# A change to a kernel

A Trainium2 kernel in raw Bass. Each change is traced through the code before it is run; then its result is given, and at the end why.

## The inputs

From the reference program:

~~~python
kernel_name = 'mk_adj_resnorm_d4_adj_r2_64a9f6'
~~~

The reference program's inputs, by name, type and shape:

~~~text
x: float32 [64, 128, 128]
adj: int32 [64, 128, 128]
nodemask: float32 [64, 128]
L0_gnn_W_fwd: float32 [128, 128]
L0_gnn_W_bwd: float32 [128, 128]
L0_gnn_W_loop: float32 [128, 128]
L0_gnn_Wg_fwd: float32 [128, 128]
L0_gnn_Wg_bwd: float32 [128, 128]
L0_gnn_Wg_loop: float32 [128, 128]
L0_gnn_b_fwd: float32 [39, 128]
L0_gnn_b_bwd: float32 [39, 128]
L0_gnn_b_loop: float32 [1, 128]
L0_gnn_bg_fwd: float32 [39, 128]
L0_gnn_bg_bwd: float32 [39, 128]
L0_gnn_bg_loop: float32 [1, 128]
L1_gnn_W: float32 [128, 128]
L1_gnn_a_1: float32 [128, 1]
L1_gnn_a_2: float32 [128, 1]
L1_gnn_a_12: float32 [128, 128]
L1_gnn_W_1: float32 [128, 128]
L1_gnn_W_2: float32 [128, 128]
L2_gnn_Wq: float32 [128, 128]
L2_gnn_bq: float32 [128]
L2_gnn_Wk: float32 [128, 128]
L2_gnn_bk: float32 [128]
L2_gnn_Wv: float32 [128, 128]
L2_gnn_bv: float32 [128]
L2_gnn_Wo: float32 [128, 128]
L2_gnn_bo: float32 [128]
L3_gnn_W: float32 [128, 128]
L3_gnn_a: float32 [32]
~~~

## The kernel

This version passes the check below. Parts that the changes do not touch are left out, as marked.

~~~python
from contextlib import ExitStack
import concourse.bass as bass
from concourse import mybir
F32 = mybir.dt.float32
BF16 = mybir.dt.bfloat16
I32 = mybir.dt.int32
ALU = mybir.AluOpType
ACT = mybir.ActivationFunctionType
AX = mybir.AxisListType
GRAPHS, N, D = 64, 128, 128
LAYERS = 4
G = 4
BATCHES = GRAPHS // G
W = G * D
HEADS = 8
HD = D // HEADS
HP = 32
HQ = 4
# ... lines 19 to 23 left out
def need(eng, sem, value):
    if not isinstance(value, int) or value > 0:
        eng.wait_ge(sem, value)
def need_or(eng, sem, value, before, count):
    if isinstance(value, int) and value <= 0:
# ... lines 29 to 35 stand in the diff
    return not isinstance(b, int) or 0 <= b < BATCHES
def every_batch(eng, body, before=False, after=0):
    for b in range(-1 if before else 0, BATCHES + after):
        body(b, b % 2, b // 2)
def later_layers(layer1, layer2, layer3):
    for t in range(BATCHES + 1):
        layer1(t)
    for t in range(-4, 0):
        layer2(t)
    for t in range(3):
        layer1(BATCHES + 1 + t)
        layer2(t)
    two_layers(layer2, layer3)
# ... lines 49 to 56 stand in the diff
    with ctx:
        def sb(name, shape, dt=F32):
            return ctx.enter_context(nc.sbuf_tensor(name, shape, dt))
        sems = {}
        def sem(name):
            if name not in sems:
                sems[name] = ctx.enter_context(nc.semaphore(name))
            return sems[name]
# ... lines 65 to 67 left out
        bank = [pair[i // 2][:, i % 2 * 512:i % 2 * 512 + 512] for i in range(8)]
        def cols(i, n=D):
            return slice(i * n, i * n + n)
        identf = sb("identf", [128, 128])
        identb = sb("identb", [128, 128], BF16)
        center = sb("center", [128, 128])
        headmask = sb("headmask", [128, HEADS])
        sel1 = sb("sel1", [128, HEADS * 128], BF16)
        sel2 = sb("sel2", [128, HEADS * 128], BF16)
# ... lines 77 to 96 left out
        bo3 = sb("bo3", [128, W], BF16)
# ... lines 98 to 113 left out
        wh_w = sb("wh_w", [128, D + 2 * HEADS])
        X = sb("X", [128, GRAPHS * D])
        mask1 = sb("mask1", [128, GRAPHS * N], BF16)
        mask2 = sb("mask2", [128, GRAPHS * N], BF16)
# ... lines 118 to 123 left out
        xT = [sb(f"xT{s}", [128, W]) for s in range(2)]
        yb = [sb(f"yb{s}", [128, W]) for s in range(4)]
# ... lines 126 to 128 left out
        loopm = [sb(f"loopm{s}", [128, W]) for s in range(2)]
        hg = [sb(f"hg{s}", [128, 2 * W]) for s in range(2)]
        vals = [sb(f"vals{s}", [128, W]) for s in range(2)]
        work = [sb(f"work{s}", [128, 2 * W]) for s in range(2)]
        uT = [hg[s][:, 0:W] for s in range(2)]
        y2 = [hg[s][:, W:2 * W] for s in range(2)]
        small_t = vals
        lk = [work[s][:, 0:W] for s in range(2)]
        e1 = loopm
        pT1 = [work[s][:, W:2 * W] for s in range(2)]
        elu = [sb(f"elu{s}", [128, W]) for s in range(2)]
        xw1 = [sb(f"xw1{s}", [128, W]) for s in range(2)]
        z1 = [sb(f"z1{s}", [128, W]) for s in range(2)]
# ... lines 142 to 146 left out
        arena = sb("arena", [128, 16 * W])
        adj = arena[:].bitcast(I32)
        P2 = [arena[:, cols(i, 2 * W)] for i in range(3)]
        pT2 = [arena[:, cols(3 + i, 2 * W)] for i in range(2)]
        kk = [arena[:, cols(5 + i, 2 * W)] for i in range(2)]
        on = [arena[:, cols(14 + i, W)] for i in range(2)]
        onT = y2[0]
        t3 = kk
        vx = [sb(f"vx{s}", [128, G * HEADS * HP]) for s in range(2)]
        nmx2 = [sb(f"nmx2{i}", [128, HEADS]) for i in range(2)]
        rd3 = [sb(f"rd3{i}", [128, HEADS]) for i in range(2)]
        oT = [sb(f"oT{i}", [128, 2 * N]) for i in range(2)]
        eT = [sb(f"eT{s}", [128, W], BF16) for s in range(2)]
        ep = sb("ep", [128, G * 128], BF16)
        block = ctx.enter_context(nc.Block())
        def v3(ap, a):
            return ap.rearrange("p (a c) -> p a c", a=a)
        def x_of(b):
            return X[:, bass.ts(b, W)]
        def adj_of(b):
            return adj[:, bass.ts(b, W)]
# ... lines 168 to 186 stand in the diff
            return len(prep) - 1
        add(hg_w["loop"][:, 0:D], nat["L0_gnn_W_loop"])
        p = add(gT["loop"][:], nat["L0_gnn_Wg_loop"])
        add(hg_w["loop"][:, D:2 * D], nat["L0_gnn_W_loop"], gT["loop"][:], p)
        first = len(prep)
# ... lines 192 to 209 left out
        def prep_copies(eng, copy, steps):
            for i in steps:
                dst = prep[i][0]
                eng.wait_ge(sem("prep_mm"), i + 1)
                copy(dst, bank[4 + i % 4][:, 0:dst.shape[-1]]).then_inc(sem("prep"), 1)
# ... lines 215 to 225 left out
        ga = sb("ga", [128, N], I32)[:]
# ... lines 227 to 234 left out
        def if_general(eng, body):
            eng.wait_ge(sem("flag_set"), 1)
            value = eng.value_load(flag[0:1, 0:1], min_val=0, max_val=1)
            with eng.If(value > 0):
                eng.wait_ge(sem("L0_norm_done"), BATCHES)
                body(eng)
                eng.wait_ge(sem("G_again"), 16 * BATCHES)
# ... lines 242 to 250 left out
        def general_sync(sp):
            def body(sp):
                def bias(r):
                    sp.wait_ge(sem("G_hg"), GRAPHS * (r + 1))
# ... lines 255 to 271 left out
                sp.wait_ge(sem("G_kept"), 16 * GRAPHS)
                for b in range(BATCHES):
                    sp.dma_start(v3(adj_of(b), G), t["adj"][bass.ts(b, G)].rearrange("g n m -> n g m")).then_inc(sem("G_again"), 16)
# ... lines 275 to 280 left out
        def general_dve(dve):
            def body(dve):
# ... lines 283 to 285 left out
                def bias(r):
                    dve.wait_ge(sem("G_onehot"), GRAPHS * (r + 1))
                    dve.wait_ge(sem("G_bias"), 64 * (r + 1))
                    nc.vector.tensor_scalar(rel[:], rel[:], 1.0, None, ALU.add).then_inc(sem("G_rel"), 1)
                def step(i, g, loop, r):
# ... lines 291 to 297 left out
                    nc.vector.tensor_scalar(onehot[:, N:2 * N], gaf, rel[:], None, ALU.is_equal).then_inc(sem("G_onehot"), 1)
# ... lines 299 to 332 left out
        def l3_weights(dve):
# ... lines 334 to 342 left out
            for part in range(3):
                at = slice(32 * part, 32 * part + 1)
                dve.wait_ge(sem("bo_set"), 2 + 2 * part)
                nc.vector.tensor_copy(bo_part[:], bo2[:]).then_inc(sem("bo_set"), 1)
                dve.wait_ge(sem("bo_set"), 3 + 2 * part)
                nc.vector.tensor_copy(v3(bo3[at, :], G), bo_part[at, :].unsqueeze(1).broadcast_to([1, G, D]))
                nc.vector.tensor_tensor(bo2[:], bo2[:], bo_part[:], ALU.subtract).then_inc(sem("bo_set"), 1)
# ... lines 350 to 355 left out
            nc.vector.tensor_reduce(a3_sum[:], v3(a3_prod[:], 2 * HEADS), AX.X, ALU.add).then_inc(sem("dve_set"), 1)
# ... lines 357 to 367 left out
        def general_pe(pe):
            pe.wait_ge(sem("top_set"), 1)
            nc.tensor.transpose(bank[7][0:1, 0:128], topmost[:], identf[:]).then_inc(sem("top_mm"), 1)
            def body(pe):
                def step(i, g, loop, r):
                    mm = nc.tensor.matmul
# ... lines 374 to 378 left out
                    if loop:
                        mm(bank[2][:, 0:2 * D], gxT, hg_w["loop"][:], start=True, stop=True).then_inc(sem("G_hg_mm"), 1)
                    else:
                        mm(bank[2][:, 0:2 * D], gxT, hg_w["fwd"][:], start=True, stop=True)
                        mm(bank[2][:, 2 * D:4 * D], gxT, hg_w["bwd"][:], start=True, stop=True).then_inc(sem("G_hg_mm"), 1)
                    pe.wait_ge(sem("G_vals"), i + 1)
                    if loop:
                        mm(bank[3][:, 0:D], onehot[:, N:2 * N], gvals[:, 0:D], start=True, stop=True).then_inc(sem("G_z_mm"), 1)
                    else:
                        mm(bank[3][:, 0:D], onehot[:, 0:N], gvals[:, 0:D], start=True, stop=False)
                        mm(bank[3][:, 0:D], onehot[:, N:2 * N], gvals[:, D:2 * D], start=False, stop=True).then_inc(sem("G_z_mm"), 1)
                general_steps(pe, step)
            if_general(pe, body)
        def general_pool(pool):
            def body(pool):
                def norm(g):
# ... lines 395 to 398 left out
                    nc.gpsimd.tensor_scalar(xg[:], yb[0][:, 0:D], gln[:, 0:1], gln[:, 2:3], ALU.add, ALU.mult)\
                      .then_inc(sem("G_norm"), 1)
                norm(0)
                with pool.Fori(1, GRAPHS) as g:
# ... lines 403 to 405 left out
        def _(sp):
            for b in range(BATCHES):
                sp.dma_start(v3(x_of(b), G), t["x"][bass.ts(b, G)].rearrange("g n d -> n g d"))\
                  .then_inc(sem(f"x_loaded{b}"), 16)
                sp.dma_start(v3(adj_of(b), G), t["adj"][bass.ts(b, G)].rearrange("g n m -> n g m"))\
                  .then_inc(sem(f"adj_loaded{b}"), 16)
            general_sync(sp)
            for b in range(BATCHES):
                sp.wait_ge(sem("L3_norm_done"), b + 1)
                sp.dma_start(out[bass.ts(b, G)].rearrange("g n d -> n g d"), v3(x_of(b), G)).then_inc(sem("stored"), 16)
            sp.wait_ge(sem("stored"), 16 * BATCHES)
        def norm_pow(pool, L, b, s, turn):
            pool.wait_ge(sem(f"L{L}_stats_done"), b + 1)
            nc.gpsimd.tensor_tensor(ln[s][:, 2 * G:3 * G], ln[s][:, G:2 * G], neghalf[:], ALU.pow)
            pool.drain()
        def norm_scale(L, b, s, graphs):
            for g in graphs:
                last = nc.gpsimd.tensor_scalar(x_of(b)[:, cols(g)], y_of(L, b)[:, cols(g)], ln[s][:, g:g + 1],
                                               ln[s][:, 2 * G + g:2 * G + g + 1], ALU.add, ALU.mult)
            if g == G - 1:
                last.then_inc(sem(f"L{L}_norm_done"), 1)
        def norm_pool(pool, L, b, s, turn):
            norm_pow(pool, L, b, s, turn)
# ... lines 429 to 436 stand in the diff
                    dve.wait_ge(sem(f"L{L - 1}_norm_done"), BATCHES - 1 + b)
            else:
                dve.wait_ge(sem(f"L{L}_norm_done"), b - 1)
        def stats_nodes(dve, L, b, s, graphs):
            dve.wait_ge(sem(f"L{L}_y_done"), b + 1)
            for g in graphs:
                nc.vector.bn_stats(bn[s][:, cols(g, 6)], y_of(L, b)[:, cols(g)])
        def stats_done(dve, L, s):
# ... lines 445 to 448 left out
            m = v3(mv[s][:], G)
            nc.vector.tensor_scalar(ln[s][:, 0:G], m[:, :, 0], -1.0, None, ALU.mult)
            nc.vector.tensor_scalar(ln[s][:, G:2 * G], m[:, :, 1], EPS, None, ALU.add)\
              .then_inc(sem(f"L{L}_stats_done"), 1)
        def stats_dve(dve, L, b, s):
            stats_nodes(dve, L, b, s, range(G))
            stats_done(dve, L, s)
        @block.gpsimd
        def _(pool):
# ... lines 458 to 461 left out
            nc.gpsimd.memset(sel1[:], 0.0)
            nc.gpsimd.memset(sel2[:], 0.0)
# ... lines 464 to 474 left out
            nc.gpsimd.tensor_copy(identb[:], identf[:]).then_inc(sem("ident"), 1)
            select(headmask[:], [[-HD, HEADS]], 0, ALU.is_ge, 0.0)
            select(headmask[:], [[HD, HEADS]], HD - 1, ALU.is_ge, 0.0, -1)
            for part in range(3):
                select(sel2[:].rearrange("p (h c) -> p h c", h=HEADS), [[-1, HEADS], [0, 128]], -32 * part)
                select(sel1[:].rearrange("p (h c) -> p h c", h=HEADS), [[-1, HEADS], [0, 128]], -32 * part - HEADS)
# ... lines 481 to 483 left out
            nc.gpsimd.memset(ep[:], 0.0).then_inc(sem("pool_ready"), 1)
            every_batch(pool, lambda b, s, turn: norm_pool(pool, 0, b, s, turn))
            general_pool(pool)
            def layer1(t):
# ... lines 488 to 491 left out
                if real(b):
                    p = v3(lk[b % 2], G)
                    pool.wait_ge(sem("L1_max"), b + 1)
                    nc.gpsimd.tensor_tensor(p, p, nm1[b % 2][:].unsqueeze(2).broadcast_to([128, G, N]), ALU.add)\
                      .then_inc(sem("L1_less_max"), 1)
                b = t - 3
                if real(b):
                    pool.wait_ge(sem("L1_elu"), b + 1)
                    nc.gpsimd.tensor_tensor(yb[b % 2][:], elu[b % 2][:], x_of(b), ALU.add)\
# ... lines 501 to 504 left out
            def layer2(t):
                if graph(t):
                    pool.wait_ge(sem("L2_max"), t + 1)
                    nc.gpsimd.tensor_tensor(v3(P2[t % 3], HEADS), v3(P2[t % 3], HEADS),
                                            nmx2[t % 2][:].unsqueeze(2).broadcast_to([128, HEADS, N]), ALU.add)\
                      .then_inc(sem("L2_less_max"), 1)
                b, j = t // G - 3, t % G
                if j == 3 and real(b):
                    norm_pow(pool, 2, b, b % 2, b // 2)
                    norm_scale(2, b, b % 2, (0, 1))
                if j == 0 and real(b - 1):
                    norm_scale(2, b - 1, (b - 1) % 2, (2, 3))
# ... lines 517 to 523 stand in the diff
                b, j = t // G, t % G
                if j == 0 and real(b - 2):
                    pool.wait_ge(sem("L3_on"), G * (b - 1))
                    y = y_of(3, b - 2)
                    nc.gpsimd.tensor_tensor(y[:], y[:], x_of(b - 2), ALU.add).then_inc(sem("L3_y_done"), 1)
# ... lines 529 to 533 left out
            later_layers(layer1, layer2, layer3)
        @block.scalar
        def _(act):
# ... lines 537 to 544 left out
            loads += [(a_cols[:, 0:1], col(t["L1_gnn_a_1"])), (a_cols[:, 1:2], col(t["L1_gnn_a_2"])),
# ... lines 546 to 548 left out
                      (a3_row[:], row(t["L3_gnn_a"], 2 * HD))]
            sems["n_params"] = 16 * len(loads)
            act.wait_ge(sem("pool_set"), 1)
            def layer0(b, s, turn):
                if real(b + 1):
                    act.wait_ge(sem("L0_xT_mm"), b + 2)
                    need(act, sem("L0_hg_mm"), b)
                    nc.scalar.copy(xT[1 - s][:], bank[0]).then_inc(sem("L0_xT"), 1)
# ... lines 557 to 573 left out
            nc.scalar.mul(qk_bias[:, 2:3], qk_bias[:, 0:1], HD ** -0.5).then_inc(sem("bq_scaled"), 1)
            prep_copies(act, nc.scalar.copy, range(first, len(prep)))
            general_act(act)
            def layer1(t):
# ... lines 578 to 598 left out
                if real(t):
# ... lines 600 to 603 left out
                    nc.scalar.copy(xT[t % 2][0:D - 1, :], bank[0][0:D - 1, :]).then_inc(sem("L1_xT"), 1)
                b = t - 2
                if real(b):
                    act.wait_ge(sem("L1_pT_mm"), b + 1)
                    need(act, sem("L1_z_mm"), b - 1)
                    nc.scalar.copy(pT1[b % 2], bank[4]).then_inc(sem("L1_pT"), 1)
# ... lines 610 to 614 left out
                if real(b):
# ... lines 616 to 619 left out
                    for i in range(2):
                        nc.scalar.copy(v3(y2x[s][:], G)[:, 2 * i:2 * i + 2, 0:D], v3(bank[3 + 2 * i], 2)[:, :, cols(1)])
                    for i in range(2):
                        last = nc.scalar.activation(v3(xw1[s][:, cols(i, 2 * D)], 2), v3(bank[3 + 2 * i], 2)[:, :, cols(0)],
                                                    ACT.Identity, bias=minus_one[:])
                    last.then_inc(sem("L1_xw"), 1)
            def layer2(t):
                b, j = t // G, t % G
                if j == 1 and real(b + 1):
# ... lines 629 to 634 stand in the diff
                    nc.scalar.copy(vx[b % 2][:].rearrange("p (a c) -> p a c", c=HP)[:, :, 0:HD],
                                   v3(bank[7], G * HEADS)).then_inc(sem("L2_v"), 1)
                if j == 2 and real(b + 1):
                    act.wait_ge(sem("L2_k_mm"), b + 2)
                    need(act, sem("L2_s_mm"), G * b)
                    if b == -1:
                        act.wait_ge(sem("kmask_set"), 2)
                        act.wait_ge(sem("mask2_made"), BATCHES)
                    k = kk[(b + 1) % 2].rearrange("p (g e n) -> p e g n", g=G, e=2)
                    for e in range(2):
                        last = nc.scalar.activation(k[:, e], v3(first_k(b), G), ACT.Identity, bias=bk2[:, e:e + 1],
                                                    scale=evenodd[:, e:e + 1])
                    last.then_inc(sem("L2_k"), 1)
                if j == 3 and real(b + 1):
                    act.wait_ge(sem("L2_q_mm"), b + 2)
                    need(act, sem("L2_s_mm"), G * b)
                    nc.scalar.activation(qT[(b + 1) % 2], first_q(b), ACT.Identity, bias=qk_bias[:, 2:3],
                                         scale=HD ** -0.5).then_inc(sem("L2_q"), 1)
# ... lines 653 to 659 stand in the diff
                    nc.scalar.activation(p, p, ACT.Exp).then_inc(sem("L2_exp"), 1)
                if graph(t - 2):
                    act.wait_ge(sem("L2_pT_mm"), t - 1)
                    need(act, sem("L2_pv_mm"), t - 3)
                    nc.scalar.copy(pT2[t % 2], pair[2]).then_inc(sem("L2_pT"), 1)
            def layer3(t):
                g = t - 4
                if graph(g):
                    act.wait_ge(sem("L3_pT_mm"), g + 1)
# ... lines 669 to 683 stand in the diff
                    nc.scalar.mul(t3[t % 2], pair[t % 2], ALPHA).then_inc(sem("L3_scaled"), 1)
                if graph(g):
# ... lines 686 to 701 stand in the diff
                nc.vector.memset(vx[s][:], 0.0)
            nc.vector.memset(bias3[:], 0.0).then_inc(sem("dve_set"), 1)
            dve.wait_ge(sem("dve_set"), 1)
            for s in range(2):
                nc.vector.memset(vx[s][:].rearrange("p (a c) -> p a c", c=HP)[:, :, HD:HD + 1], 1.0)
            prep_copies(dve, nc.vector.tensor_copy, range(first))
            dve.wait_ge(sem("L0_params"), 64)
            rest = hg_bias
            for part in range(3):
                row = slice(32 * part, 32 * part + 1)
                nc.vector.tensor_copy(bias_part[:], rest[:]).then_inc(sem("bias_split"), 1)
                dve.wait_ge(sem("bias_split"), 2 * part + 1)
                for i in range(2):
                    nc.vector.tensor_copy(bias3[row, cols(i, 2 * D)], bias_part[row, :])
                nc.vector.tensor_tensor(bias_rest[:], rest[:], bias_part[:], ALU.subtract).then_inc(sem("bias_split"), 1)
                dve.wait_ge(sem("bias_split"), 2 * part + 2)
                rest = bias_rest
            def layer0(b, s, turn):
                if real(b):
# ... lines 721 to 723 left out
                    nc.vector.tensor_scalar(mask1[:, bass.ts(b, W)], adj_of(b), 0.0, MASKED, ALU.is_le, ALU.mult)
                    dve.wait_ge(sem("L0_gate"), b + 1)
                    for i in range(2):
                        last = nc.vector.tensor_tensor(v3(vals[s][:, cols(i, 2 * D)], 2), v3(bank[1 + 3 * s + i], 4)[:, 0:4:2, :],
                                                       v3(hg[s][:, cols(i, 2 * D)], 2), ALU.mult)
                    last.then_inc(sem("L0_vals"), 1)
                if real(b - 1):
                    dve.wait_ge(sem("L0_z_mm"), b)
                    y_slot_free(dve, 0, b - 1)
                    nc.vector.scalar_tensor_tensor(yb[1 - s][:], bank[3], 0.0, x_of(b - 1), ALU.max, ALU.add)\
# ... lines 734 to 736 left out
            for s in range(2):
                nc.vector.memset(v3(y2x[s][:], G)[:, :, D:D + 1], 1.0)
                nc.vector.memset(xT[s][96:128, :], 1.0).then_inc(sem("ones_row"), 1)
            dve.wait_ge(sem("L0_top"), BATCHES)
# ... lines 741 to 744 left out
            def layer1(t):
                if real(t):
                    nc.vector.tensor_scalar(mask2[:, bass.ts(t, W)], adj_of(t), 0.0, MASKED, ALU.is_equal, ALU.mult)\
# ... lines 748 to 752 left out
                if real(b):
# ... lines 754 to 758 left out
                    nc.vector.tensor_reduce(nm1[s][:], v3(lk[s], G), AX.X, ALU.max, negate=True).then_inc(sem("L1_max"), 1)
# ... lines 760 to 766 left out
                if real(b):
                    s = b % 2
                    dve.wait_ge(sem("L1_z_mm"), b + 1)
                    nc.vector.reciprocal(rd1[s][:].rearrange("p (i g) -> p i g", i=2), v3(pair[3], 2)[:, :, D:2 * D + 2:D + 1])\
# ... lines 771 to 776 left out
            def layer2(t):
                b, j = t // G, t % G
                if graph(t):
                    p = P2[t % 3].rearrange("p (s e n) -> p s e n", s=4, e=2)
                    s = quad[:].rearrange("p (s e n) -> p s e n", s=4, e=4)[:, :, 0:2]
                    dve.wait_ge(sem("L2_s_mm"), t + 1)
# ... lines 783 to 788 stand in the diff
                    dve.wait_ge(sem("L2_masked"), t + 1)
                    need(dve, sem("L2_less_max"), t - 1)
                    nc.vector.tensor_reduce(nmx2[t % 2][:], v3(P2[t % 3], HEADS), AX.X, ALU.max, negate=True)\
                      .then_inc(sem("L2_max"), 1)
                g = t - 4
                if graph(g):
                    o = bank[7][:, 0:2 * N].rearrange("p (h c) -> p h c", h=HEADS)
                    dve.wait_ge(sem("L2_out_mm"), g + 1)
                    nc.vector.reciprocal(rd3[g % 2][:], o[:, :, HD]).then_inc(sem("L2_rden"), 1)
                    if g % G == 0:
                        need(dve, sem("L2_onT_mm"), g // G - 1)
                    dve.wait_ge(sem("L2_rden"), g + 1)
                    nc.vector.tensor_tensor(v3(on[g // G % 2][:, cols(g % G)], HEADS), o[:, :, 0:HD],
                                            rd3[g % 2][:].unsqueeze(2).broadcast_to([128, HEADS, HD]), ALU.mult)\
                      .then_inc(sem("L2_on"), 1)
                if j < 2 and real(b - 3):
                    stats_nodes(dve, 2, b - 3, (b - 3) % 2, (2 * j, 2 * j + 1))
                last = b - 2 == BATCHES - 1
                if j == (0 if last else 2) and real(b - 2):
                    dve.wait_ge(sem("L2_onT_mm"), b - 1)
                    need(dve, sem("L2_o_mm"), b - 2)
                    nc.vector.tensor_copy(onT, out_bank(b - 2)).then_inc(sem("L2_onT"), 1)
                if j == (1 if last else 3) and real(b - 2):
                    dve.wait_ge(sem("L2_o_mm"), b - 1)
                    y_slot_free(dve, 2, b - 2)
                    nc.vector.tensor_tensor(yb[b % 2][:], out_bank(b - 2), x_of(b - 2), ALU.add).then_inc(sem("L2_y_done"), 1)
            def layer3(t):
                g = t - 5
                o = bank[7][:, 2 * N:4 * N].rearrange("p (h c) -> p h c", h=HEADS)
                if graph(g):
# ... lines 819 to 821 left out
                    nc.vector.reciprocal(rd3[g % 2][:], o[:, :, HD]).then_inc(sem("L3_rden"), 1)
                    dve.wait_ge(sem("L3_rden"), g + 1)
                    nc.vector.tensor_tensor(v3(y_of(3, g // G)[:, cols(g % G)], HEADS), o[:, :, 0:HD],
# ... lines 825 to 844 stand in the diff
                if j == 3 and real(b - 2):
                    stats_done(dve, 3, b % 2)
                if graph(t - 1):
                    dve.wait_ge(sem("L3_leaky"), t)
                    need(dve, sem("L3_less_max"), t - 2)
                    nc.vector.tensor_reduce(nmx2[(t - 1) % 2][:], v3(p, HEADS), AX.X, ALU.max, negate=True)\
# ... lines 851 to 853 left out
            later_layers(layer1, layer2, layer3)
        @block.tensor
        def _(pe):
            mm = nc.tensor.matmul
            pe.wait_ge(sem("ident"), 1)
            pe.wait_ge(sem("L0_params"), 64)
            prep_pe(pe, range(first))
            def transposes(dst, src, n):
                for i in range(n):
                    last = nc.tensor.transpose(dst[:, cols(i)], src[:, cols(i)], identf[:])
                return last
            def layer0(b, s, turn):
                if real(b):
# ... lines 867 to 870 left out
                    for i in range(2):
                        mm(bank[1 + 3 * s + i], ones[:], bias3[:], start=True, stop=False)
                        for g in range(2):
                            last = mm(bank[1 + 3 * s + i][:, cols(g, 2 * D)], xT[s][:, cols(2 * i + g)], hg_w["loop"][:],
                                      start=False, stop=g == 1)
                    last.then_inc(sem("L0_hg_mm"), 1)
                if real(b + 1):
                    pe.wait_ge(sem(f"x_loaded{b + 1}"), 16)
                    need(pe, sem("L0_xT"), b + 1)
                    transposes(bank[0], x_of(b + 1), G).then_inc(sem("L0_xT_mm"), 1)
# ... lines 881 to 889 left out
            prep_pe(pe, range(first, len(prep)))
            general_pe(pe)
            def layer1(t):
                b = t - 1
                if real(b):
# ... lines 895 to 897 left out
                    mm(bank[1], bil[:], xT[s][:], start=True, stop=True).then_inc(sem("L1_u_mm"), 1)
                    need(pe, sem("L1_leaky"), b)
                    mm(bank[2], identb[:], mask1[:, bass.ts(b, W)], start=True, stop=False)
                if real(t):
                    pe.wait_ge(sem("L0_norm_done"), t + 1)
                    need(pe, sem("L1_xT"), t)
                    transposes(bank[0], x_of(t), G).then_inc(sem("L1_xT_mm"), 1)
                if real(b):
                    pe.wait_ge(sem("L1_uT"), b + 1)
                    for g in range(G):
                        last = mm(bank[2][:, cols(g)], uT[s][:, cols(g)], xT[s][:, cols(g)], start=False, stop=g == G - 1)
# ... lines 909 to 915 left out
                if real(b):
                    need_or(pe, sem("L1_xw"), b, sem("L0_y_done"), BATCHES)
                    for g in range(G):
                        last = mm(bank[3 + 2 * (g // 2)][:, cols(g % 2, 2 * D)], xT[s][:, cols(g)], w12c[:], start=True, stop=True)
                    last.then_inc(sem("L1_xw_mm"), 1)
                b = t - 2
                if real(b):
                    pe.wait_ge(sem("L1_pT"), b + 1)
                    pe.wait_ge(sem("L1_xw"), b + 1)
                    need(pe, sem("L1_z"), b)
# ... lines 926 to 937 stand in the diff
                pe.wait_ge(sem("L2_onT"), b + 1)
                if b == 0:
                    pe.wait_ge(sem("bo_set"), 8)
                mm(out_bank(b), ones[:], bo3[:], start=True, stop=False)
                for g in range(G):
                    last = mm(out_bank(b)[:, cols(g)], onT[:, cols(g)], oT_w[:], start=False, stop=g == G - 1)
                last.then_inc(sem("L2_o_mm"), 1)
            def layer2(t):
                b, j = t // G, t % G
                s = b % 2
                if graph(t):
                    if j == 0:
                        pe.wait_ge(sem("L2_k"), b + 1)
                        pe.wait_ge(sem("L2_q"), b + 1)
                    need(pe, sem("L2_masked"), t)
                    for i in range(4):
# ... lines 954 to 959 stand in the diff
                        last = mm(bank[7][:, cols(g)], xT[s][:, cols(g)], vT_w[:], start=True, stop=True)
                    last.then_inc(sem("L2_v_mm"), 1)
                if j == 2 and real(b + 1):
                    pe.wait_ge(sem("L2_xT"), b + 2)
                    need(pe, sem("L2_v"), b + 1)
                    need(pe, sem("L2_on"), t - 4)
                    mm(first_k(b), kT_w[:], xT[1 - s][:], start=True, stop=True).then_inc(sem("L2_k_mm"), 1)
                if j == 3 and real(b - 2) and b - 2 < BATCHES - 2:
                    back(b - 2)
                if j == 3 and real(b + 1):
                    pe.wait_ge(sem("L2_k"), b + 2)
                    if b < 0:
# ... lines 972 to 977 stand in the diff
                    need(pe, sem("L2_oT"), g)
                    if j == 0:
# ... lines 980 to 991 stand in the diff
                if graph(t - 2):
                    pe.wait_ge(sem("L2_exp"), t - 1)
                    need(pe, sem("L2_pT"), t - 2)
                    for i in range(2):
                        last = transposes(bank[4 + i], P2[(t - 2) % 3][:, cols(i, W)], HQ)
                    last.then_inc(sem("L2_pT_mm"), 1)
                g = t - 4
                if graph(g):
                    pe.wait_ge(sem("L2_oT"), g + 1)
                    need(pe, sem("L2_on"), g)
                    if j == 1 and real(b):
                        pe.wait_ge(sem("L2_v"), b + 1)
                    if j == 2 and real(b + 1):
# ... lines 1005 to 1010 stand in the diff
                    if b == 0:
                        pe.wait_ge(sem("L1_z"), BATCHES)
# ... lines 1013 to 1018 stand in the diff
                    need(pe, sem("L2_oT"), min(t - 2, GRAPHS))
                    project_out(b - 2)
# ... lines 1021 to 1043 stand in the diff
                    need(pe, sem("L3_on"), g)
                    if g % G == 0:
                        pe.wait_ge(sem("L3_v"), g // G + 1)
                    for h in range(HEADS):
                        last = mm(bank[7][HP * (h % 4):HP * (h % 4) + HP, cols(h // 4)],
                                  vx[g // G % 2][:, cols(HEADS * (g % G) + h, HP)], pT2[g % 2][:, cols(h)],
                                  start=True, stop=True)
# ... lines 1051 to 1084 stand in the diff
            later_layers(layer1, layer2, layer3)
def kernel(**inputs):
    import numpy as np
    import concourse.bacc as bacc
# ... lines 1089 to 1095 left out
    out = nc.dram_tensor("out", (GRAPHS, N, D), F32, kind="ExternalOutput").ap()
# ... lines 1097 to 1099 left out
~~~

## The check

Each version is built for the chip and then run in the instruction-level simulator with its race detector on. The run must end, and the outputs must be finite and agree with the reference within bounds. A version can fail by a data race, a semaphore race, a deadlock, NaN or inf, wrong values, a read of memory that it has not written, or a refusal by the build. The simulator fills memory that was never written with NaN and refuses most reads of bytes that still belong to an earlier tile.

## Change 1, to the kernel above

~~~diff
--- before.py
+++ after.py
@@ -29,7 +29,8 @@
         eng.wait_ge(before, count)
     else:
         eng.wait_ge(sem, value)
-AHEAD, BEHIND = 5, 13
+AHEAD, BEHIND = 4, 13
+LAP = 6
 def graph(t):
     return 0 <= t < GRAPHS
 def real(b):
@@ -49,8 +50,8 @@
 def two_layers(layer2, layer3):
     for t in range(3, GRAPHS):
         layer2(t)
-    for t in range(-AHEAD, GRAPHS + BEHIND):
-        layer2(GRAPHS + AHEAD + t)
+    for t in range(GRAPHS + BEHIND):
+        layer2(GRAPHS + t)
         layer3(t)
 def build(nc, t, out):
     ctx = ExitStack()
@@ -168,19 +169,21 @@
         def heads_of(mask, b, g):
             return mask[:, bass.ts(G * b + g, N)].unsqueeze(1).broadcast_to([128, HQ, N])
         def y_of(L, b):
-            return yb[b % 4 if L == 3 else b % 2]
+            return yb[(b + 2) % 4 if L == 3 else b % 2]
         def z_of(g, n):
             return bank[6 + g // 2][:, g % 2 * (D + 1):g % 2 * (D + 1) + n]
         def first_k(b):
             return bank[1] if b < 0 else bank[7]
         def first_q(b):
             return bank[5] if b < 0 else bank[7]
-        def early(t):
-            return bank[3] if t < 0 else bank[6]
+        def rows_of(t):
+            return P2[(t + GRAPHS) % 3]
+        def pv_bank(g):
+            return bank[6] if g < GRAPHS - 1 else bank[4]
         def proj(t):
             return bank[0] if t < 0 else bank[6]
         def out_bank(b):
-            return bank[6] if b < BATCHES - 2 else bank[4]
+            return bank[5] if b == BATCHES - 2 else bank[6]
         prep = []
         def add(dst, lhsT, rhs=None, after=-1):
             prep.append((dst, lhsT, rhs, after))
@@ -429,8 +432,8 @@
             norm_scale(L, b, s, range(G))
         def y_slot_free(dve, L, b):
             if L == 3:
-                if b < 2:
-                    dve.wait_ge(sem("L2_norm_done"), BATCHES - 1 + b)
+                if b in (2, 3):
+                    dve.wait_ge(sem("L2_norm_done"), BATCHES - 3 + b)
                 need(dve, sem("L3_norm_done"), b - 3)
             elif b < 2:
                 if L > 0:
@@ -517,7 +520,7 @@
             def layer3(t):
                 if graph(t - 1):
                     pool.wait_ge(sem("L3_max"), t)
-                    p = P2[(t - 1) % 3]
+                    p = rows_of(t - 1)
                     nc.gpsimd.tensor_tensor(v3(p, HEADS), v3(p, HEADS),
                                             nmx2[(t - 1) % 2][:].unsqueeze(2).broadcast_to([128, HEADS, N]), ALU.add)\
                       .then_inc(sem("L3_less_max"), 1)
@@ -629,6 +632,18 @@
                     act.wait_ge(sem("L2_xT_mm"), b + 2)
                     need(act, sem("L2_v_mm"), b)
                     nc.scalar.copy(xT[(b + 1) % 2][:], proj(t - 1)).then_inc(sem("L2_xT"), 1)
+                if t in (GRAPHS - 3, GRAPHS + 1):
+                    first = t - GRAPHS + 3 >> 2
+                    act.wait_ge(sem("L3_xT_mm"), first + 1)
+                    nc.scalar.copy(xT[first][:], bank[6]).then_inc(sem("L3_xT"), 1)
+                if t == GRAPHS - 1:
+                    act.wait_ge(sem("L3_eT_mm"), 1)
+                    nc.scalar.copy(eT[0][:], bank[7].bitcast(BF16)[:, 0:W]).then_inc(sem("L3_eT"), 1)
+                if t == GRAPHS:
+                    act.wait_ge(sem("L3_v_mm"), 1)
+                    act.wait_ge(sem("L2_pv_mm"), GRAPHS - G)
+                    nc.scalar.copy(vx[0][:].rearrange("p (a c) -> p a c", c=HP)[:, :, 0:HD],
+                                   v3(bank[7], G * HEADS)).then_inc(sem("L3_v"), 1)
                 if j == 1 and real(b):
                     act.wait_ge(sem("L2_v_mm"), b + 1)
                     need(act, sem("L2_pv_mm"), G * (b - 1))
@@ -653,7 +668,7 @@
                 if graph(t - 3):
                     act.wait_ge(sem("L2_pv_mm"), t - 2)
                     need(act, sem("L2_out_mm"), t - 4)
-                    nc.scalar.copy(oT[(t - 3) % 2][:], bank[6][:, 0:2 * N]).then_inc(sem("L2_oT"), 1)
+                    nc.scalar.copy(oT[(t - 3) % 2][:], pv_bank(t - 3)[:, 0:2 * N]).then_inc(sem("L2_oT"), 1)
                 if graph(t - 1):
                     act.wait_ge(sem("L2_less_max"), t)
                     p = P2[(t - 1) % 3]
@@ -669,15 +684,15 @@
                     need(act, sem("L3_pv_mm"), g - 1)
                     nc.scalar.copy(pT2[g % 2], pair[2]).then_inc(sem("L3_pT"), 1)
                 b, k = (t + AHEAD - 1) // G, (t + AHEAD - 1) % G
-                if real(b):
-                    if k == 0:
+                if real(b) and b > 0:
+                    if k == 0 and b > 1:
                         act.wait_ge(sem("L3_xT_mm"), b + 1)
                         need(act, sem("L3_v_mm"), b - 1)
-                        nc.scalar.copy(xT[b % 2][:], early(t - 1)).then_inc(sem("L3_xT"), 1)
+                        nc.scalar.copy(xT[b % 2][:], bank[6]).then_inc(sem("L3_xT"), 1)
                     if k == 2:
                         act.wait_ge(sem("L3_eT_mm"), b + 1)
                         need(act, sem("L3_s_mm"), G * (b - 1))
-                        nc.scalar.copy(eT[b % 2][:], early(t - 1).bitcast(BF16)[:, 0:W]).then_inc(sem("L3_eT"), 1)
+                        nc.scalar.copy(eT[b % 2][:], bank[6].bitcast(BF16)[:, 0:W]).then_inc(sem("L3_eT"), 1)
                 if graph(t):
                     act.wait_ge(sem("L3_s_mm"), t + 1)
                     need(act, sem("L3_leaky"), t - 1)
@@ -686,16 +701,27 @@
                     act.wait_ge(sem("L3_pv_mm"), g + 1)
                     need(act, sem("L3_out_mm"), g - 1)
                     nc.scalar.copy(oT[g % 2][:], bank[7][:, 0:2 * N]).then_inc(sem("L3_oT"), 1)
-                if k == 3 and real(b):
+                if k == 3 and real(b) and b > 0:
                     act.wait_ge(sem("L3_v_mm"), b + 1)
                     need(act, sem("L3_pv_mm"), G * (b - 1))
                     nc.scalar.copy(vx[b % 2][:].rearrange("p (a c) -> p a c", c=HP)[:, :, 0:HD],
-                                   v3(early(t - 1), G * HEADS)).then_inc(sem("L3_v"), 1)
+                                   v3(bank[6], G * HEADS)).then_inc(sem("L3_v"), 1)
                 if graph(t - 2):
                     act.wait_ge(sem("L3_less_max"), t - 1)
-                    p = P2[(t - 2) % 3]
+                    p = rows_of(t - 2)
                     nc.scalar.activation(p, p, ACT.Exp).then_inc(sem("L3_exp"), 1)
             later_layers(layer1, layer2, layer3)
+        def split_e(dve, b, o):
+            e = v3(o[:, 0:G * 2 * HEADS], G)
+            dve.wait_ge(sem("L3_e_mm"), b + 1)
+            need(dve, sem("L3_eT_mm"), b)
+            for part in range(3):
+                at = v3(ep[:], G)[:, :, 32 * part:32 * part + 2 * HEADS]
+                need(dve, sem("L3_split"), 5 * b + 2 * part)
+                nc.vector.tensor_copy(at, e).then_inc(sem("L3_split"), 1)
+                if part < 2:
+                    dve.wait_ge(sem("L3_split"), 5 * b + 2 * part + 1)
+                    nc.vector.tensor_tensor(e, e, at, ALU.subtract).then_inc(sem("L3_split"), 1)
         @block.vector
         def _(dve):
             for s in range(2):
@@ -783,6 +809,8 @@
                     need(dve, sem("L2_pT_mm"), t - 2)
                     nc.vector.tensor_tensor(p, s, mask2[:, cols(t)].unsqueeze(1).unsqueeze(1).broadcast_to([128, 4, 2, N]), ALU.add)\
                       .then_inc(sem("L2_masked"), 1)
+                if t == GRAPHS - 2:
+                    split_e(dve, 0, bank[7])
                 if j == 2 and real(b - 3):
                     stats_done(dve, 2, (b - 3) % 2)
                 if graph(t):
@@ -825,20 +853,15 @@
                                             rd3[g % 2][:].unsqueeze(2).broadcast_to([128, HEADS, HD]), ALU.mult)\
                       .then_inc(sem("L3_on"), 1)
                 b, k = (t + AHEAD - 1) // G, (t + AHEAD - 1) % G
-                if k == 1 and real(b):
-                    e = v3(early(t - 1)[:, 0:G * 2 * HEADS], G)
-                    dve.wait_ge(sem("L3_e_mm"), b + 1)
-                    need(dve, sem("L3_eT_mm"), b)
-                    for part in range(3):
-                        at = v3(ep[:], G)[:, :, 32 * part:32 * part + 2 * HEADS]
-                        need(dve, sem("L3_split"), 5 * b + 2 * part)
-                        nc.vector.tensor_copy(at, e).then_inc(sem("L3_split"), 1)
-                        if part < 2:
-                            dve.wait_ge(sem("L3_split"), 5 * b + 2 * part + 1)
-                            nc.vector.tensor_tensor(e, e, at, ALU.subtract).then_inc(sem("L3_split"), 1)
+                if k == 1 and real(b) and b > 0:
+                    split_e(dve, b, bank[6])
                 b, j = t // G, t % G
                 if graph(t - 1):
-                    p = P2[(t - 1) % 3]
+                    p = rows_of(t - 1)
+                    if t <= 3:
+                        dve.wait_ge(sem("L2_pT_mm"), GRAPHS - 3 + t)
+                    if t <= 2:
+                        dve.wait_ge(sem("L2_less_max"), GRAPHS - 2 + t)
                     dve.wait_ge(sem("L3_scaled"), t)
                     need(dve, sem("L3_pT_mm"), t - 3)
                     nc.vector.tensor_tensor(p, pair[(t - 1) % 2], t3[(t - 1) % 2], ALU.max).then_inc(sem("L3_leaky"), 1)
@@ -926,12 +949,43 @@
                     for g in range(G):
                         last = mm(z_of(g, D + 1), pT1[b % 2][:, cols(g)], y2x[b % 2][:, cols(g, D + 1)], start=True, stop=True)
                     last.then_inc(sem("L1_z_mm"), 1)
+            def scores(t):
+                b, j = t // G, t % G
+                if not graph(t):
+                    return
+                if j == 0:
+                    pe.wait_ge(sem("L3_eT"), b + 1)
+                if t < 2:
+                    pe.wait_ge(sem("L2_masked"), GRAPHS)
+                need(pe, sem("L3_leaky"), t - 1)
+                for i in range(2):
+                    o = bank[2 * (t % 2) + i]
+                    mm(o, identb[:], heads_of(mask2, b, j), start=True, stop=False)
+                    mm(o, eT[b % 2][:, cols(j)], sel1[:, cols(i, HQ * 128)], start=False, stop=False)
+                    for h in range(HQ):
+                        last = mm(o[:, cols(h)], sel2[:, cols(HQ * i + h)], eT[b % 2][:, cols(j)],
+                                  start=False, stop=h == HQ - 1)
+                last.then_inc(sem("L3_s_mm"), 1)
+            def logit_terms(b, o):
+                for i in range(G):
+                    last = mm(o[:, cols(i, 2 * HEADS)], xT[b % 2][:, cols(i)], wh_w[:, D:], start=True, stop=True)
+                last.then_inc(sem("L3_e_mm"), 1)
+            def terms_back(b, o):
+                pe.wait_ge(sem("L3_split"), 5 * (b + 1))
+                for i in range(G):
+                    last = nc.tensor.transpose(o.bitcast(BF16)[:, cols(i)], ep[:, cols(i)], identb[:])
+                last.then_inc(sem("L3_eT_mm"), 1)
+            def values(b, o):
+                for i in range(G):
+                    last = mm(o[:, cols(i)], xT[b % 2][:, cols(i)], wh_w[:, 0:D], start=True, stop=True)
+                last.then_inc(sem("L3_v_mm"), 1)
             def back(b):
                 if b < BATCHES - 2:
                     need(pe, sem("L2_oT"), G * (b + 2))
+                elif b == BATCHES - 2:
+                    pe.wait_ge(sem("L2_pT"), GRAPHS)
                 else:
-                    pe.wait_ge(sem("L2_pT"), GRAPHS)
-                    need(pe, sem("L2_y_done"), b)
+                    pe.wait_ge(sem("L3_v"), 2)
                 pe.wait_ge(sem("L2_on"), G * (b + 1))
                 transposes(out_bank(b), on[b % 2], G).then_inc(sem("L2_onT_mm"), 1)
             def project_out(b):
@@ -954,6 +1008,17 @@
                         rows = slice(HP * i, HP * i + HP)
                         last = mm(bank[i][:, 0:2 * N], qT[s][rows, cols(j)], kk[s][rows, cols(j, 2 * N)], start=True, stop=True)
                     last.then_inc(sem("L2_s_mm"), 1)
+                if GRAPHS <= t < GRAPHS + LAP:
+                    scores(t - GRAPHS)
+                if t == GRAPHS - 2:
+                    pe.wait_ge(sem("L3_xT"), 1)
+                    pe.wait_ge(sem("L2_v"), BATCHES)
+                    pe.wait_ge(sem("L2_on"), t - 4)
+                    logit_terms(0, bank[7])
+                if t == GRAPHS:
+                    pe.wait_ge(sem("L3_eT"), 1)
+                    pe.wait_ge(sem("L2_on"), t - 4)
+                    values(0, bank[7])
                 if j == 1 and real(b):
                     need(pe, sem("L2_on"), t - 4)
                     for g in range(G):
@@ -972,6 +1037,9 @@
                         pe.wait_ge(sem("L1_xw"), BATCHES)
                     need(pe, sem("L2_on"), t - 4)
                     mm(first_q(b), qT_w[:], xT[1 - s][:], start=True, stop=True).then_inc(sem("L2_q_mm"), 1)
+                if t == GRAPHS - 1:
+                    pe.wait_ge(sem("L2_on"), t - 4)
+                    terms_back(0, bank[7])
                 g = t - 3
                 if graph(g):
                     pe.wait_ge(sem("L2_pT"), g + 1)
@@ -980,12 +1048,16 @@
                         need(pe, sem("L2_y_done"), b - 2)
                     if j == 1 and real(b + 1):
                         pe.wait_ge(sem("L2_xT"), b + 2)
+                    if t == GRAPHS - 3:
+                        pe.wait_ge(sem("L3_xT"), 1)
+                    if t == GRAPHS + 1:
+                        pe.wait_ge(sem("L3_xT"), 2)
                     if j == 3:
                         need(pe, sem("L2_onT"), b - 1)
                     if j == 3:
                         pe.wait_ge(sem("L2_v"), g // G + 1)
                     for h in range(HEADS):
-                        last = mm(bank[6][HP * (h % 4):HP * (h % 4) + HP, cols(h // 4)],
+                        last = mm(pv_bank(g)[HP * (h % 4):HP * (h % 4) + HP, cols(h // 4)],
                                   vx[g // G % 2][:, cols(HEADS * (g % G) + h, HP)], pT2[g % 2][:, cols(h)],
                                   start=True, stop=True)
                     last.then_inc(sem("L2_pv_mm"), 1)
@@ -1005,6 +1077,12 @@
                         pe.wait_ge(sem("L2_k"), b + 2)
                     if j == 3 and real(b + 1):
                         pe.wait_ge(sem("L2_q"), b + 2)
+                    if t == GRAPHS - 2:
+                        pe.wait_ge(sem("L3_split"), 5)
+                    if t == GRAPHS - 1:
+                        pe.wait_ge(sem("L3_eT"), 1)
+                    if t == GRAPHS:
+                        pe.wait_ge(sem("L3_v"), 1)
                     transposes(bank[7], oT[g % 2], 2).then_inc(sem("L2_out_mm"), 1)
                 if j == 0 and real(b + 1):
                     pe.wait_ge(sem("L1_norm_done"), b + 2)
@@ -1013,6 +1091,11 @@
                     need(pe, sem("L2_oT"), t - 2)
                     need(pe, sem("L2_y_done"), b - 2)
                     transposes(proj(t), x_of(b + 1), G).then_inc(sem("L2_xT_mm"), 1)
+                if t == GRAPHS - 4:
+                    pe.wait_ge(sem("L2_norm_done"), 1)
+                    pe.wait_ge(sem("L2_oT"), t - 2)
+                    pe.wait_ge(sem("L2_y_done"), b - 2)
+                    transposes(proj(t), x_of(0), G).then_inc(sem("L3_xT_mm"), 1)
                 if t == GRAPHS + 2:
                     back(BATCHES - 2)
                 if j == 3 and real(b - 2) and b - 2 < BATCHES - 1:
@@ -1021,23 +1104,11 @@
                 if t == GRAPHS + 4:
                     back(BATCHES - 1)
                 if t == GRAPHS + 5:
+                    pe.wait_ge(sem("L3_xT"), 3)
                     project_out(BATCHES - 1)
             def layer3(t):
-                b, j = t // G, t % G
-                if graph(t):
-                    if j == 0:
-                        pe.wait_ge(sem("L3_eT"), b + 1)
-                    need(pe, sem("L3_leaky"), t - 1)
-                    if t == 1:
-                        pe.wait_ge(sem("L3_xT"), 2)
-                    for i in range(2):
-                        o = bank[2 * (t % 2) + i]
-                        mm(o, identb[:], heads_of(mask2, b, j), start=True, stop=False)
-                        mm(o, eT[b % 2][:, cols(j)], sel1[:, cols(i, HQ * 128)], start=False, stop=False)
-                        for h in range(HQ):
-                            last = mm(o[:, cols(h)], sel2[:, cols(HQ * i + h)], eT[b % 2][:, cols(j)],
-                                      start=False, stop=h == HQ - 1)
-                    last.then_inc(sem("L3_s_mm"), 1)
+                if t >= LAP:
+                    scores(t)
                 g = t - 4
                 if graph(g):
                     pe.wait_ge(sem("L3_pT"), g + 1)
@@ -1051,34 +1122,33 @@
                     last.then_inc(sem("L3_pv_mm"), 1)
                 if graph(t - 3):
                     pe.wait_ge(sem("L3_exp"), t - 2)
-                    need_or(pe, sem("L3_pT"), t - 3, sem("L2_y_done"), BATCHES)
+                    need_or(pe, sem("L3_pT"), t - 3, sem("L2_y_done"), BATCHES - 1)
                     for i in range(2):
-                        last = transposes(bank[4 + i], P2[(t - 3) % 3][:, cols(i, W)], HQ)
+                        last = transposes(bank[4 + i], rows_of(t - 3)[:, cols(i, W)], HQ)
                     last.then_inc(sem("L3_pT_mm"), 1)
                 b, k = (t + AHEAD) // G, (t + AHEAD) % G
-                if real(b):
-                    o = early(t)
+                if real(b) and b > 0:
+                    o = bank[6]
                     if k == 0:
                         pe.wait_ge(sem("L2_norm_done"), b + 1)
-                        need_or(pe, sem("L3_v"), b, sem("L2_masked"), GRAPHS)
+                        pe.wait_ge(sem("L3_v"), b)
+                        if b == 1:
+                            pe.wait_ge(sem("L2_oT"), GRAPHS - 2)
+                        if b == 2:
+                            pe.wait_ge(sem("L2_onT"), BATCHES)
                         transposes(o, x_of(b), G).then_inc(sem("L3_xT_mm"), 1)
                     if k == 1:
                         pe.wait_ge(sem("L3_xT"), b + 1)
-                        if t == 0:
-                            pe.wait_ge(sem("L2_y_done"), BATCHES - 1)
-                        for i in range(G):
-                            last = mm(o[:, cols(i, 2 * HEADS)], xT[b % 2][:, cols(i)], wh_w[:, D:], start=True, stop=True)
-                        last.then_inc(sem("L3_e_mm"), 1)
+                        if b == 1:
+                            pe.wait_ge(sem("L2_oT"), GRAPHS - 1)
+                        if b == 2:
+                            pe.wait_ge(sem("L2_y_done"), BATCHES)
+                        logit_terms(b, o)
                     if k == 2:
-                        pe.wait_ge(sem("L3_split"), 5 * (b + 1))
-                        for i in range(G):
-                            last = nc.tensor.transpose(o.bitcast(BF16)[:, cols(i)], ep[:, cols(i)], identb[:])
-                        last.then_inc(sem("L3_eT_mm"), 1)
+                        terms_back(b, o)
                     if k == 3:
                         pe.wait_ge(sem("L3_eT"), b + 1)
-                        for i in range(G):
-                            last = mm(o[:, cols(i)], xT[b % 2][:, cols(i)], wh_w[:, 0:D], start=True, stop=True)
-                        last.then_inc(sem("L3_v_mm"), 1)
+                        values(b, o)
                 if graph(g):
                     pe.wait_ge(sem("L3_oT"), g + 1)
                     transposes(bank[7][:, 2 * N:4 * N], oT[g % 2], 2).then_inc(sem("L3_out_mm"), 1)
~~~

### Trace

1. The hunks in order.
- Constants: AHEAD goes from 5 to 4; LAP=6 is new.
- two_layers: t now runs over 0..76, calling layer2(64+t) then layer3(t).
- Maps: y_of(3,b)=yb[(b+2)%4]; rows_of(t)=P2[(t+64)%3]; pv_bank is bank 6, or bank 4 for graph 63; out_bank is 5 for batch 14, else 6.
- y_slot_free: the L2_norm_done wait moves to b=2,3.
- Pool layer3: uses rows_of.
- ACT layer2: copies for L3 xT at t=61 and 65, eT at 63, vx at 64; oT reads pv_bank.
- ACT layer3: the per-batch xT/eT/vx copies are limited to b>0 and read bank 6.
- DVE: split_e is a helper, called at layer2(62) on bank 7 and for b>0 on bank 6; new L2_pT_mm and L2_less_max waits guard the first rows.
- PE: helpers scores, logit_terms, terms_back, values; back() has new waits; layer2 gets scores at 64..69, batch 0 work at 60, 62, 63, 64, and L3_xT waits; layer3 starts scores at t=6 and its projections at b=1.

2. P2 reuse. rows_of(0)=P2[1], last held by graph 61. DVE layer3(1) waits `L2_pT_mm >= GRAPHS - 3 + t` = 62, so graph 61 has been transposed. t=2 gives 63 for graph 62 in P2[2]; t=3 gives 64 for graph 63 in P2[0]. nmx2[0] was last read by Pool for graph 62: the wait is 63 at t=1, and 64 at t=2 for nmx2[1]. Both counts fit.

3. yb reuse. L3 batches 0 and 1 take yb[2] and yb[3], which layer 2 does not name. Batch 2 takes yb[0], last used by L2 batch 14, with wait 15; batch 3 takes yb[1] with wait 16. Batch 4 waits L3_norm_done 1, for batch 0 in yb[2]. Lines 126-128 are left out, but y_of itself is consistent.

4. Batch 0, start. PE layer2(60) waits L2_oT 58, so oT(57) has left bank 6, then transposes x_of(0) there. ACT layer2(61) has first=(61-64+3)>>2=0 and copies to xT[0]. The last reader of xT[0] was batch 14's v matmul at t=57, earlier on PE; the Trainium skill's TensorE page says matmuls complete in program order. pv(58) at t=61 waits L3_xT 1. Is DVE stuck at split_e in layer2(62)? PE logit_terms there waits L3_xT 1 (ACT 61), L2_v 16 (ACT 61) and L2_on 58 (DVE 61), all earlier, so it proceeds.

5. Batch 0, rest. out(58) on bank 7 waits L3_split 5. At t=63 terms_back waits L2_on 59 and split 5; ACT layer2(63) copies eT[0]; out(59) waits L3_eT 1. DVE layer2(62) also waits L2_onT_mm 14, met by PE back(13) at t=63. Before it PE needs masked 63, written earlier in DVE layer2(62), and L2_oT 60 from ACT 62. At t=64 values(0) waits L2_on 60; ACT waits L3_v_mm 1 and L2_pv_mm 60, so vx[0] is free of graphs 56..59; out(60) waits L3_v 1. This chain completes.

6. Scores moved earlier. scores(0), at PE layer2(64), waits L2_masked 64 and takes banks 0,1; scores(1) takes banks 2,3 at 65. scores(2) waits L3_leaky 1, from DVE layer3(1), an earlier trip. scores(3) waits leaky 2, from DVE layer3(2), after split_e(1), whose L3_e_mm 2 comes from PE layer3(1). No cycle up to here.

7. Banks 4 and 5. pv(63) at PE layer2(66) waits L2_pT 64, so bank 4 is evacuated. back(14) into bank 5 waits L2_pT 64 too. L3 transposes(0) at PE layer3(3) wait y_done 15, batch 14's read of bank 5; bank 4 was read before L2_oT 64, waited by out(63) at PE layer2(67). Closed by those lines.

8. Bank 6 for batch 1. PE layer3(0): transposes x_of(1) after L2_oT 62. ACT layer2(65) copies xT[1]; pv(62) waits L3_xT 2. PE layer3(1): logit_terms after L2_oT 63. DVE layer3(2): split. PE layer3(2): terms_back. ACT layer3(3), t+3=6 so k=2: eT[1]. PE layer3(3): waits L3_eT 2, runs values(1) into bank 6. ACT then has to copy that to vx[1], at t+3=7, which is t=4, k=3, b=1. That is the second L3_v increment; the first was at ACT layer2(64).

9. Who waits for L3_v 2? PE layer2(68) has `if t == GRAPHS + 4: back(BATCHES - 1)`, and back(15) takes the else arm: `pe.wait_ge(sem("L3_v"), 2)`. So PE stands inside layer2(68), loop trip 4, before its layer3(4). Can ACT reach the copy in its layer3(4)? Its order there, with g=t-4=0:
- `act.wait_ge(sem("L3_pT_mm"), g + 1)`: 1, met by PE layer3(3).
- graph(4): L3_s_mm 5, met by scores(4) at the head of PE layer2(68), which needs L3_leaky 3 from DVE layer3(3) and L3_eT 2.
- `if graph(g):` then `act.wait_ge(sem("L3_pv_mm"), g + 1)`: value 1.
- Only afterwards `if k == 3 and real(b) and b > 0:` with the vx copy that increments L3_v.

10. Where does L3_pv_mm become 1? Only in PE layer3, at g=t-4=0, hence layer3(4). two_layers calls `layer2(GRAPHS + t)` and then `layer3(t)`, so PE layer3(4) follows layer2(68). The circle: PE back(15) waits L3_v 2; ACT waits L3_pv_mm 1 before it gives L3_v 2; PE gives L3_pv_mm 1 only after back(15). Could another increment serve? L3_v is incremented in two places, at ACT layer2(64), once, and at k==3 for b≥1, first at t=4. L3_pv_mm has one site. All the ACT lines between are printed, so nothing hidden reorders them. Each queue is in order for its waits, so no schedule escapes.

11. Does something earlier fail instead? ACT layer3(3) needs L3_eT_mm 2, given by PE layer3(2). PE layer3(3) needs L3_exp 1, from ACT layer3(2), which needs L3_less_max 1 from Pool layer3(1). DVE layer2(66) waits L2_onT_mm 15 from back(14), placed after out(62), which needs L2_on 62 from DVE 65. All are reached. DVE layer2(68) then waits L2_onT_mm 16, behind the same blocked back(15).

12. Further places, briefly. project_out(15) at PE layer2(69) waits L3_xT 3, which ACT layer3(5) would give before its pv wait, so that one has no circle. Operands of the helpers are those of the removed code, on PSUM banks 6 or 7, and no new SBUF is taken.

13. Weighing: buffer reuse up to trip 3 is ordered by printed waits, and no race stands out. The certain fault is the circle between PE layer2(68) and ACT layer3(4), on every schedule. The forecast is a hang with no stores completed.

Verdict before the run: it deadlocks (chance of passing: 4 in 100).

### Result

The version deadlocked.

~~~text
DeadlockException: Deadlock detected!
simulate(): machine quiescent with 13 timeline(s) still parked — deadlock:
  Core 0: PE waits for ACT, ACT waits for PE.
  The program has branches, so an instruction said to be still to come may never run.
  Core 0: PE is stuck at I-10016 (EventSemaphore, just before kernel.py:886): L3_v (Sem216) is 1 and must be >= 2. ACT I-2555 (TensorCopy, kernel.py:707) would add 1, but comes 1 instruction after I-2553, where ACT is stuck; 14 more instructions would add to it.
  Core 0: ACT is stuck at I-2553 (TensorCopy, kernel.py:703): L3_pv_mm (Sem222) is 0 and must be >= 1. PE I-10030 (Matmult, kernel.py:1119) would add 1, but comes 13 instructions after I-10016, where PE is 
~~~

## Trying a fix

Steps 9 and 10 found this: PE's L3_v is 1 of 2 in back(15), ACT's L3_pv_mm 0 of 1 in layer3(4). Bank 6 truly needs that wait, so ACT must copy vx before its oT wait; L3_pv_mm G * (b - 1) suffices for reuse.

~~~diff
--- before.py
+++ after.py
@@ -698,8 +698,4 @@
                     need(act, sem("L3_leaky"), t - 1)
                     nc.scalar.mul(t3[t % 2], pair[t % 2], ALPHA).then_inc(sem("L3_scaled"), 1)
-                if graph(g):
-                    act.wait_ge(sem("L3_pv_mm"), g + 1)
-                    need(act, sem("L3_out_mm"), g - 1)
-                    nc.scalar.copy(oT[g % 2][:], bank[7][:, 0:2 * N]).then_inc(sem("L3_oT"), 1)
                 if k == 3 and real(b) and b > 0:
                     act.wait_ge(sem("L3_v_mm"), b + 1)
@@ -707,4 +703,8 @@
                     nc.scalar.copy(vx[b % 2][:].rearrange("p (a c) -> p a c", c=HP)[:, :, 0:HD],
                                    v3(bank[6], G * HEADS)).then_inc(sem("L3_v"), 1)
+                if graph(g):
+                    act.wait_ge(sem("L3_pv_mm"), g + 1)
+                    need(act, sem("L3_out_mm"), g - 1)
+                    nc.scalar.copy(oT[g % 2][:], bank[7][:, 0:2 * N]).then_inc(sem("L3_oT"), 1)
                 if graph(t - 2):
                     act.wait_ge(sem("L3_less_max"), t - 1)
~~~

At t=4 the copy needs only L3_v_mm 2, from PE layer3(3), so back(15) is released. vx[1] is free, since ACT already waited for L2_pv_mm 64. For later batches the copy needs L3_pv_mm 4(b-1), given one trip earlier. project_out(15) then gets L3_xT 3 from ACT layer3(5). The remaining risk is a race or a left-out wait in trips after 4, which the hang hid; the printed counts there fit. Chance of passing: 85 in 100.

The patched version passed the check.

The pass confirms that the circle is gone and that no second fault shows in the simulator; the patched version was not run on a chip. The patch cures the fault and keeps all of the change, but each oT copy in a `k == 3` trip now stands behind the vx copy. "ACT must copy vx before its oT wait" is too strong: moving `back(BATCHES - 1)` behind PE's `pv`, with its DVE readers, is another possible place, which was not run.

## Why change 1 failed

The deciding rule comes from the code and the message: an engine cannot pass its own unmet wait, so a signal behind that wait cannot release the engine that has to meet it. In the starting kernel the same ACT order was harmless, because `back` waited on `L2_pT` and `L2_y_done`, not on `L3_v`. A chip (not run) would hang too; the Trainium skill's page on debugging hangs names unsatisfiable semaphore waits as a cause.

The trace in hindsight. Steps 9 and 10 decided it.

Step 1 is inexact in "the per-batch xT/eT/vx copies are limited to b>0": the `L3_xT` copy has `if k == 0 and b > 1`, so batch 1 is copied in ACT `layer2` at t = 65, as step 8 has it. This does not touch the circle. Step 12 places the helpers on banks 6 or 7, but `scores` writes `bank[2 * (t % 2) + i]`, banks 0 to 3, as step 6 has it; this does not touch the circle either.

Step 3 notes that lines 126-128 are left out, but rests on `y_of`. The trace named no second fault, and the patched version showed none. Its pass supports, for the simulator only, the buffer and bank reuse that steps 2 to 8 argued from the waits.

To carry over. When a wait is changed to name another semaphore, for example that of a later stage in a software pipeline, find the exact trip and position of the matching increment, and check every wait ahead of it on that engine against work the waiting engine issues only afterwards, whether the dependence is direct or runs through a third engine.
